# A change to a kernel

A Trainium2 kernel in raw Bass. Each change is traced through the code before it is run; then its result is given, and at the end why.

## The inputs

The reference program's inputs, by name, type and shape:

~~~text
x: float32 [12500, 128]
src: int32 [200000]
dst: int32 [200000]
edge_attr_64: float32 [200000, 64]
L0_gnn_W1: float32 [256, 128]
L0_gnn_b1: float32 [128]
L0_gnn_W2: float32 [128, 1]
L0_gnn_b2: float32 [1]
L0_gnn_Wl: float32 [128, 128]
L0_gnn_bl: float32 [128]
L1_gnn_W1: float32 [320, 128]
L1_gnn_b1: float32 [128]
L1_gnn_ln_g: float32 [128]
L1_gnn_ln_b: float32 [128]
L1_gnn_W2: float32 [128, 128]
L1_gnn_b2: float32 [128]
L1_gnn_gate_w: float32 [64, 1]
L1_gnn_gate_b: float32 [1]
L1_gnn_W_ih: float32 [384, 128]
L1_gnn_b_ih: float32 [384]
L1_gnn_W_hh: float32 [384, 128]
L1_gnn_b_hh: float32 [384]
~~~

## The kernel

This version passes the check below. Parts that the changes do not touch are left out, as marked.

~~~python
from contextlib import ExitStack, contextmanager
import concourse.bass as bass
from concourse import mybir
from concourse.alu_op_type import AluOpType as ALU
ACT = mybir.ActivationFunctionType
F32 = mybir.dt.float32
BF16 = mybir.dt.bfloat16
I32 = mybir.dt.int32
I16 = mybir.dt.int16
P = 128
N = 12500
E = 200000
D = 128
DE = 64
TILES = -(-N // P)
LASTROWS = N - (TILES - 1) * P
CHUNKS = -(-E // P)
BLOCKS = -(-(CHUNKS + TILES - 1) // P)
STEPS = BLOCKS * P
G = 8
R = 4
GROUPS = STEPS // G
BODIES = GROUPS // R
# ... lines 24 to 28 left out
LOW = (1 << 14) - 1
PAD = BASE | (LOW << 14)
assert N <= LOW and EP * EC == E and BODIES * R * G == STEPS and E % P == 64
# ... lines 32 to 39 left out
    def sem(name):
        held.append(nc.alloc_semaphore(name))
        return held[-1]
# ... lines 43 to 48 left out
def constants_stage(nc, s, ins):
    with nc.Block() as block:
# ... lines 51 to 58 left out
        def _(dve):
# ... lines 60 to 64 left out
            dve.tensor_scalar(s.minus_part[:, :], s.part_i[:, 0:1], -1.0, None, ALU.mult)
# ... lines 66 to 77 left out
            dve.tensor_scalar(s.sign[:, 1:8], s.bit[:, 0:7], -2.0, 1.0, ALU.mult, ALU.add)
# ... lines 79 to 81 left out
            dve.tensor_tensor(s.flip[:, 0:8], s.sign[:, 0:8], s.sign[:, 1:9], ALU.mult)
def weights_work(nc, s, ins, ctx, turn):
    sb = lambda name, shape, dt: ctx.enter_context(nc.sbuf_tensor(name, shape, dt))
    sem = s.sem
# ... lines 86 to 97 left out
    w_in, zeroed, chain = sem("weights_in"), sem("w_zeroed"), sem("w_chain")
# ... lines 99 to 103 left out
    def load(sp):
        w1 = ins["L1_gnn_W1"]
        sp.wait_ge(zeroed, 1)
# ... lines 107 to 138 left out
    def clear(dve):
        dve.memset(raw[:, 2:4, :], 0.0).then_inc(zeroed, 1)
        dve.memset(long[:, 3 * D:4 * D], 0.0)
    def centre(dve):
# ... lines 143 to 145 left out
        dve.tensor_scalar(mean[:, :], total[:, :], 1.0 / D, None, ALU.mult).then_inc(chain, 1)
# ... lines 147 to 151 left out
    def copy_turned(dve):
# ... lines 153 to 157 left out
        dve.tensor_tensor(u[:, :], u_ps[:, 0:1], b2[:, :], ALU.add).then_inc(copied, 1)
        dve.tensor_tensor(long[:, 4 * D:6 * D], bi[:, 0:2 * D], bh[:, 0:2 * D], ALU.add)
# ... lines 160 to 200 left out
    _, before, adds, _, left = sort_plan()[-1]
# ... lines 202 to 204 left out
def sort_on_vector(dve, keys, flip, sort_dve, sort_evac, beside={}):
# ... lines 206 to 209 left out
    for n, (e, before, adds, at, left) in enumerate(sort_plan()):
# ... lines 211 to 229 left out
        if e[0] == "flip":
            for q in range(4):
                dve.tensor_scalar(quarter(b, q), quarter(a, q), flip[:, e[1]:e[1] + 1], None,
                                  ALU.mult).then_inc(sort_dve, 1)
# ... lines 234 to 244 left out
    for e, before, adds, at, left in sort_plan():
# ... lines 246 to 257 left out
    for e, before, adds, at, left in sort_plan():
# ... lines 259 to 264 left out
def prepare_stage(nc, s, ins):
    with ExitStack() as ctx:
        sb = lambda name, shape, dt: ctx.enter_context(nc.sbuf_tensor(name, shape, dt))
        sem = s.sem
        keys = [sb("keys_even", [P, ROW], F32), sb("keys_odd", [P, ROW], F32)]
        src_i = sb("src_i", [P, EC], I32)
        dst_i = sb("dst_i", [P, EC], I32)
        dkey = sb("dkey", [P, EC], I32)
        dst_next = sb("dst_next", [P, EC], I32)
        padkey = sb("padkey", [P, P], I32)
# ... lines 275 to 279 left out
        turn = ctx.enter_context(nc.psum_tensor("turn", [P, 16, P], F32))
        xtp = ctx.enter_context(nc.psum_tensor("xtp", [P, 2, 4, P], F32))
        abp = ctx.enter_context(nc.psum_tensor("abp", [P, 2, 2, 2 * D], F32))
        load_weights, store_weights, turn_weights, fold_weights, clear_weights, beside = weights_work(
            nc, s, ins, ctx, turn)
# ... lines 285 to 293 left out
        with nc.Block() as block:
            @block.sync
            def _(sp):
# ... lines 297 to 306 left out
                def load_x(i):
# ... lines 308 to 312 left out
                    if full == 1:
                        sp.wait_ge(x_pad, 1)
                        sp.dma_start(xs[0:LASTROWS, i % 4, 1, :],
                                     ins["x"][(TILES - 1) * P:N, :]).then_inc(x_in[i % 4], 16)
# ... lines 317 to 319 left out
                sp.dma_start(s.bx[0:N, D:2 * D], ins["x"][:, :]).then_inc(x_copied, 16)
# ... lines 321 to 333 left out
                for i in range(NG):
# ... lines 335 to 338 left out
                    out = s.bx[2 * i * P:(2 * i + full) * P, 0:D].rearrange("(t p) d -> p t d", p=P)
                    sp.dma_start(out, ab[:, i % 4, 0:full, :]).then_inc(b_out[i % 4], 16)
                    if full == 1:
                        sp.dma_start(s.bx[(TILES - 1) * P:N, 0:D],
# ... lines 343 to 348 left out
                sp.dma_start(s.keys0.rearrange("(p c) e -> p (c e)", p=P),
                             keys[left].bitcast(I32)[:, :]).then_inc(keys_out, 16)
# ... lines 351 to 402 left out
            def _(dve):
                clear_weights(dve)
                dve.memset(dst_next[:, :], LOW)
                dve.memset(s.falls[:, :], 0.0).then_inc(next_clear, 1)
                dve.memset(padkey[:, :], PAD)
                dve.memset(keys[1].bitcast(I32)[:, EC:ROW], PAD)
                dve.memset(keys[0].bitcast(I32)[:, :], PAD).then_inc(sort_dve, 1)
# ... lines 410 to 421 left out
                dve.tensor_tensor(keys[0].bitcast(I32)[0:EP, 0:EC], src_i[0:EP, :], dst_i[0:EP, :],
# ... lines 423 to 426 left out
                dve.scalar_tensor_tensor(dst_next[0:EP, :], dst_next[0:EP, :], 0, dst_i[0:EP, :],
                                         ALU.add, ALU.is_lt, accum_out=s.falls[0:EP, :])
                sort_on_vector(dve, keys, s.flip, sort_dve, sort_evac, beside)
def regroup_stage(nc, s, ins):
    with ExitStack() as ctx:
        sb = lambda name, shape, dt: ctx.enter_context(nc.sbuf_tensor(name, shape, dt))
        sem = s.sem
        keys = [sb("by_tile_even", [P, ROW], F32), sb("by_tile_odd", [P, ROW], F32)]
        src_i, dst_i, number = (sb(n, [P, EC], I32) for n in ("src_again", "dst_again", "edge_number"))
        tile = sb("edge_tile", [P, EC], I32)
        edge, key, features = sb("edge_idx", [P, 1], I32), sb("edge_key_rows", [P, 1], I32), sb("ef_rows", [P, DE], F32)
        turn = ctx.enter_context(nc.psum_tensor("turn_again", [P, 16, P], F32))
        count = ctx.enter_context(nc.psum_tensor("falls_counted", [P, 512], F32))
# ... lines 440 to 448 left out
        with nc.Block() as block:
            @block.sync
            def _(sp):
                with sp.If(unsorted(sp, mybir.EngineType.SP)):
# ... lines 453 to 458 left out
                    sp.dma_start(s.order.rearrange("(p c) a -> p (c a)", p=P),
                                 keys[1 - left].bitcast(I32)[:, :]).then_inc(order_out, 16)
# ... lines 461 to 499 left out
            def _(dve):
                dve.wait_ge(counted, 1)
                dve.tensor_scalar(s.unsorted[:, :], count[0:1, 0:1], 1.0, None, ALU.min).then_inc(flag_made, 1)
                with dve.If(unsorted(dve, mybir.EngineType.DVE)):
                    dve.memset(keys[1].bitcast(I32)[:, EC:ROW], BASE | ((1 << 25) - 1))
                    dve.memset(keys[0].bitcast(I32)[:, :], BASE | ((1 << 25) - 1)).then_inc(sort_dve, 1)
# ... lines 506 to 511 left out
                    dve.tensor_tensor(keys[0].bitcast(I32)[0:EP, 0:EC], tile[0:EP, :], number[0:EP, :],
                                      ALU.bitwise_or).then_inc(sort_dve, 1)
                    dve.tensor_scalar(dst_i[0:EP, :], dst_i[0:EP, :], 14, BASE, ALU.logical_shift_left,
                                      ALU.bitwise_or).then_inc(keyed, 1)
                    dve.wait_ge(keyed, 2)
                    dve.tensor_tensor(dst_i[0:EP, :], dst_i[0:EP, :], src_i[0:EP, :],
                                      ALU.bitwise_or).then_inc(keyed, 2)
                    sort_on_vector(dve, keys, s.flip, sort_dve, sort_evac)
                    dve.wait_ge(sort_dve, done)
                    dve.tensor_scalar(keys[1 - left].bitcast(I32)[:, :],
                                      keys[left].bitcast(I32)[:, :], (1 << 18) - 1, None,
                                      ALU.bitwise_and).then_inc(sort_dve, 1)
def schedule_stage(nc, s):
    LAYERS = (0, 1)
    with ExitStack() as ctx:
        def sb(name, shape, dt):
            return [ctx.enter_context(nc.sbuf_tensor(f"{name}_{l}", shape, dt)) for l in LAYERS]
        def sem(name):
            return [s.sem(f"{name}_{l}") for l in LAYERS]
        lastkey, ends_i = sb("lastkey", [P, BLOCKS], I32), sb("ends_i", [P, BLOCKS], I32)
        ends, ended = sb("ends", [P, BLOCKS], F32), sb("ended", [P, BLOCKS, TILES], BF16)
        final = sb("final_step", [P, 1], F32)
        past = sb("past", [P, STEPS], BF16)
        chunk_of = sb("chunk_of", [P, BLOCKS], I32)
        rows = sb("rows", [P, BLOCKS, P], I32)
        stepkey, side = sb("stepkey", [P, STEPS], F32), sb("side", [P, STEPS], I32)
        crow = sb("crow", [1, STEPS], F32)
        tile_i, edge_i = sb("tile_i", [1, STEPS], I16), sb("edge_i", [1, STEPS], I16)
        columns = sb("columns_sb", [P, GROUPS, 2, G], I32)
        side_rows = ctx.enter_context(nc.sbuf_tensor("side_rows", [P, BLOCKS, P], I32))
        place_rows = sb("place_rows_sb", [P, BLOCKS, P], BF16)
        counted = ctx.enter_context(nc.psum_tensor("counted", [P, 4, 512], F32))
        few = [ctx.enter_context(nc.psum_tensor(f"few_{l}", [P, 512], F32)) for l in LAYERS]
        turned = ctx.enter_context(nc.psum_tensor("keys_turned", [P, 2, 4, P], F32))
        last_in, chain, ended_made, ended_counted = sem("last_in"), sem("chain"), sem("ended"), sem("ended_counted")
        past_made, listed_up, counted_up = sem("past_made"), sem("listed_up"), sem("counted_up")
# ... lines 548 to 554 stand in the diff
            @block.sync
            def _(sp):
                for l, keys in enumerate((s.keys0, s.keys1)):
                    view = keys[0:STEPS, :].rearrange("(p j) e -> p j e", j=BLOCKS)[:, :, P - 1:P]
                    with nc.allow_non_contiguous_dma(reason="one key of each chunk"):
                        sp.dma_start(lastkey[l][:, :].rearrange("p (j a) -> p j a", a=1), view).then_inc(last_in[l], 16)
                for l in LAYERS:
                    sp.wait_ge(tiles_made[l], 1)
                    sp.dma_start(s.tile_of[l][:, :], tile_i[l][:, :]).then_inc(stored[l], 16)
# ... lines 564 to 570 stand in the diff
                                 place_rows[l][:, :, :]).then_inc(stored[l], 16)
                for l in LAYERS:
                    sp.wait_ge(stored[l], 16 * (3 + l))
            @block.gpsimd
            def _(pool):
                for l, keys in enumerate((s.keys0, s.keys1)):
                    pool.wait_ge(chunk_made[l], 1)
                    for b in range(BLOCKS):
                        pool.indirect_dma_start(
                            out=rows[l][:, b, :], out_offset=None, in_=keys[:, :],
                            in_offset=bass.IndirectOffsetOnAxis(ap=chunk_of[l][:, b:b + 1], axis=0),
                        ).then_inc(rows_in[l], 16)
            @block.tensor
            def _(pe):
                for l in LAYERS:
                    pe.wait_ge(ended_made[l], 1)
                    for j in range(BLOCKS):
                        last = nc.tensor.matmul(few[l][0:TILES, 0:1], ended[l][:, j, :], s.ones_b[:, 0:1],
                                                start=(j == 0), stop=(j == BLOCKS - 1))
                    last.then_inc(ended_counted[l], 1)
                for l in LAYERS:
                    pe.wait_ge(past_made[l], 1)
                    for b in range(BLOCKS):
                        last = nc.tensor.matmul(few[l][:, b:b + 1], past[l][0:TILES, b * P:(b + 1) * P],
                                                s.ones_b[0:TILES, 0:1], start=True, stop=True)
                    last.then_inc(listed_up[l], 1)
                for l in LAYERS:
                    if l:
                        pe.wait_ge(made[0], 1 + len(widths))
                    for b, w in enumerate(widths):
                        last = nc.tensor.matmul(counted[:, b, 0:w], s.ones_b[0:TILES, :],
                                                past[l][0:TILES, b * 512:b * 512 + w], start=True, stop=True)
                    last.then_inc(counted_up[l], 1)
# ... lines 604 to 613 left out
            def _(dve):
                for l in LAYERS:
# ... lines 616 to 619 left out
                    dve.tensor_scalar(ends[l][:, :], ends_i[l][:, :], float(TILES - 1), None,
                                      ALU.min).then_inc(chain[l], 1)
                    dve.wait_ge(chain[l], 2)
                    for j in range(BLOCKS):
                        last = dve.tensor_scalar(ended[l][:, j, :], s.lane_f[:, 0:TILES], ends[l][:, j:j + 1], None,
                                                 ALU.is_ge)
                    last.then_inc(ended_made[l], 1)
                for l in LAYERS:
                    dve.wait_ge(ended_counted[l], 1)
                    dve.tensor_tensor(final[l][0:TILES, :], few[l][0:TILES, 0:1], s.part_f[0:TILES, 0:1],
                                      ALU.add).then_inc(chain[l], 1)
# ... lines 631 to 635 left out
                    dve.tensor_tensor(chunk_of[l][:, :], s.lane_step[:, :], few[l][:, 0:BLOCKS],
                                      ALU.subtract).then_inc(chunk_made[l], 1)
                for l in LAYERS:
                    dve.wait_ge(counted_up[l], 1)
                    for b, w in enumerate(widths):
                        cut = slice(b * 512, b * 512 + w)
                        last = dve.tensor_copy(tile_i[l][:, cut], counted[0:1, b, 0:w])
                        if l == 1:
                            dve.tensor_tensor(crow[l][:, cut], s.step_f[0:1, cut], counted[0:1, b, 0:w],
                                              ALU.subtract).then_inc(chain[l], 1)
                    last.then_inc(tiles_made[l], 1)
                    if l == 1:
                        dve.wait_ge(chain[l], 3 + len(widths))
                        dve.tensor_scalar(edge_i[l][:, :], crow[l][:, :], 2.0, float((E - P) // 64),
                                          ALU.mult, ALU.min).then_inc(tiles_made[l], 1)
                    for n, (b, e) in enumerate(quads):
                        n += l * len(quads)
                        dve.wait_ge(turned_up, n + 1)
                        dve.tensor_copy(stepkey[l][:, b * P:e * P],
                                        turned[:, n % 2].rearrange("p k e -> p (k e)")[:, 0:(e - b) * P]
                                        ).then_inc(evac, 1)
                    dve.wait_ge(evac, (l + 1) * len(quads))
                    dve.tensor_scalar(columns[l][:, :, 0, :],
                                      stepkey[l].bitcast(I32).rearrange("p (g k) -> p g k", k=G), LOW, None,
                                      ALU.bitwise_and).then_inc(made[l], 1)
                    dve.tensor_scalar(side[l][:, :], stepkey[l].bitcast(I32)[:, :], 14, LOW,
                                      ALU.logical_shift_right, ALU.bitwise_and).then_inc(chain[l], 1)
                    dve.wait_ge(chain[l], 4 + l * len(widths))
                    for b, w in enumerate(widths):
                        cut = slice(b * 512, b * 512 + w)
                        groups = slice(b * 512 // G, (b * 512 + w) // G)
                        last = dve.scalar_tensor_tensor(
                            columns[l].bitcast(F32)[:, groups, 1, :],
# ... lines 669 to 674 stand in the diff
                    dve.tensor_scalar(side_rows[:, :, :], rows[l][:, :, :], 14, LOW,
                                      ALU.logical_shift_right, ALU.bitwise_and).then_inc(rows_made[l], 1)
                    dve.wait_ge(rows_made[l], 1)
                    tile = few[l][:, 0:BLOCKS].rearrange("p (b a) -> p b a", a=1).to_broadcast([P, BLOCKS, P])
                    dve.scalar_tensor_tensor(place_rows[l][:, :, :], tile, -float(P), side_rows[:, :, :],
                                             ALU.mult, ALU.add).then_inc(rows_made[l], 1)
def loop_groups(engine, steps, lead):
    for q in range(R):
        steps(q, q, 0)
    with engine.Fori(1, BODIES) as o:
        for q in range(R):
            steps(o * R + q, q, o)
    for q in range(lead):
        steps(GROUPS + q, q, BODIES)
def has(g, back):
    return not isinstance(g, int) or 0 <= g - back < GROUPS
def used(g, n):
    return not isinstance(g, int) or g >= n
def edge_stage0(nc, s, ins):
    W = D + 1
    with ExitStack() as ctx:
        sb = lambda name, shape, dt: ctx.enter_context(nc.sbuf_tensor(name, shape, dt))
        ps = lambda name, shape, dt: ctx.enter_context(nc.psum_tensor(name, shape, dt))
        sem = s.sem
        cols = [sb(f"cols{q}", [P, 2, G], I32) for q in range(R)]
        spread = [sb(f"spread{q}", [P, G * P], BF16) for q in range(R)]
        bx = [sb(f"bxrows{q}", [P, G, 2 * D + 1], F32) for q in range(R)]
        hotT = [sb(f"hotT{i}", [P, G * P], F32) for i in range(2)]
        hotw = [sb(f"hotw{i}", [P, G, P], F32) for i in range(2)]
        h = sb("h", [P, G, D], F32)
        off, off_made = sb("off", [P, G * P], F32), sem("off_made")
        logit = sb("logit", [P, 2, G], F32)
        sig = sb("sig", [P, 2, G], F32)
# ... lines 708 to 713 left out
        w_in, zeroed, steps_in = sem("w2_in"), sem("zeroed"), sem("steps_in")
# ... lines 715 to 722 left out
        acc = s.acc
        with nc.Block() as block:
            @block.sync
            def _(sp):
                def load_cols(g, q):
                    sp.dma_start(cols[q][:, :, :].rearrange("p a k -> p (a k)"),
                                 s.columns[0].rearrange("p g a k -> p (g a k)")[:, bass.ds(g * (2 * G), 2 * G)]
                                 ).then_inc(cols_in[q], 16)
                def load_spread(g, q):
                    row = s.place_rows[0].rearrange("s e -> (s e)").rearrange("(a n) -> a n", a=1)
                    sp.dma_start(spread[q][:, :], row[:, bass.ds(g * (G * P), G * P)].to_broadcast([P, G * P])
                                 ).then_inc(spread_in[q], 16)
                for q in range(R):
                    load_cols(q, q)
                sp.dma_start(tile_of[:, :], s.tile_of[0][:, :]).then_inc(steps_in, 16)
                for q in range(R):
                    load_spread(q, q)
                with nc.allow_non_contiguous_dma(reason="a row for every partition"):
                    sp.dma_start(w2[:, :], ins["L0_gnn_W2"].rearrange("d a -> a d").to_broadcast([P, D])
                                 ).then_inc(w_in, 16)
                    sp.dma_start(b2[:, :], ins["L0_gnn_b2"].rearrange("(a d) -> a d", a=1).to_broadcast([P, 1])
                                 ).then_inc(w_in, 16)
                with sp.Fori(1, BODIES) as o:
                    for q in range(R):
                        sp.wait_ge(hotT_made, (o - 1) * R + q + 1)
                        sp.sem_inc(sp_go, 1)
                        load_spread(o * R + q, q)
                        sp.wait_ge(hotw_made, (o - 1) * (2 * R) + 2 * q + 2)
                        sp.sem_inc(sp_go, 1)
                        sp.wait_ge(rows_in[q], o * (16 * G))
                        sp.sem_inc(sp_go, 1)
                        load_cols(o * R + q, q)
# ... lines 755 to 767 stand in the diff
                with pool.Fori(1, BODIES) as o:
                    for q in range(R):
                        pool.wait_ge(cols_in[q], o * 16 + 16)
                        pool.wait_ge(scattered, (o - 1) * (2 * R) + 2 * q + 2)
                        pool.sem_inc(issue, 1)
# ... lines 773 to 779 stand in the diff
                        par = q % 2
                        tiles = load_values(nc, mybir.EngineType.PE, tile_of[0:1, bass.ds(g * G, G)], TILES - 1)
                        pe.wait_ge(hotT_made, g + 1)
                        for half in range(2):
                            if used(g, 1):
                                pe.wait_ge(pre_used, g * 2 + half - 1)
                            for k in range(4 * half, 4 * half + 4):
                                last = nc.tensor.matmul(pre[:, k, :], hotT[par][:, k * P:(k + 1) * P],
                                                        s.near[:, bass.ds(tiles[k], 1), :], start=True, stop=True)
                            last.then_inc(pre_made, 1)
                    if has(g, 1):
                        v = (q - 1) % R
                        for half in range(2):
                            pe.wait_ge(hotw_made, g * 2 + half - 1)
                            if used(g, 2):
                                pe.wait_ge(added, g * G + 4 * half - 12)
                            for k in range(4 * half, 4 * half + 4):
                                last = nc.tensor.matmul(out[:, k // 2, k % 2, 0:W], hotw[v % 2][:, k, :],
                                                        bx[v][:, k, D:D + W], start=True, stop=True)
                            last.then_inc(scattered, 1)
                loop_groups(pe, steps, 1)
# ... lines 801 to 807 stand in the diff
                        act.wait_ge(spread_in[q], o * 16 + 16)
                        if used(g, 1):
                            act.wait_ge(hotT_made, g)
                        act.sem_inc(act_go, 1)
                        nc.scalar.activation(off[:, :], spread[q][:, :], ACT.Square,
                                             bias=s.minus_part[:, 0:1]).then_inc(off_made, 1)
                        act.wait_ge(off_made, g + 1)
                        if used(g, 2):
                            act.wait_ge(pre_made, g * 2 - 2)
                        act.sem_inc(act_go, 1)
                        nc.scalar.activation(hotT[par][:, :], off[:, :], ACT.Relu, bias=s.one[:, 0:1],
                                             scale=-1.0).then_inc(hotT_made, 1)
                    if has(g, 1):
                        act.wait_ge(dotted, g)
                        if used(g, 3):
                            act.wait_ge(mask_made, g - 2)
                        act.sem_inc(act_go, 1)
                        nc.scalar.activation(sig[:, other, :], logit[:, other, :], ACT.Sigmoid,
                                             bias=b2[:, 0:1]).then_inc(sig_made, 1)
                        act.wait_ge(sig_made, g)
                        if used(g, 3):
                            act.wait_ge(hotw_made, g * 2 - 4)
                        act.sem_inc(act_go, 1)
                        nc.scalar.activation(mask[:, other, :], sig[:, other, :], ACT.Identity,
                                             bias=tiny[:, 0:1]).then_inc(mask_made, 1)
                loop_groups(act, steps, 1)
            @block.vector
            def _(dve):
                dve.memset(tiny[:, :], 1e-30)
# ... lines 837 to 843 stand in the diff
                        v = (q - 1) % R
                        dve.wait_ge(rows_in[v], o * (16 * G) + (0 if q == 0 else 16 * G))
                        if used(g, 2):
                            dve.wait_ge(dotted, g - 1)
                        for half in range(2):
                            dve.wait_ge(pre_made, g * 2 + half - 1)
                            cut = slice(4 * half, 4 * half + 4)
                            dve.tensor_tensor(h[:, cut, :], pre[:, cut, :], bx[v][:, cut, 0:D],
                                              ALU.add).then_inc(pre_used, 1)
                        if used(g, 3):
                            dve.wait_ge(sig_made, g - 2)
                        for half in range(2):
                            dve.wait_ge(pre_used, g * 2 + half - 1)
                            for k in range(4 * half, 4 * half + 4):
                                last = dve.scalar_tensor_tensor(h[:, k, :], h[:, k, :], 0.0, w2[:, :], ALU.max,
                                                                ALU.mult, accum_out=logit[:, other, k:k + 1])
                        last.then_inc(dotted, 1)
                    if has(g, 2):
                        tiles = load_values(nc, mybir.EngineType.DVE, tile_of[0:1, bass.ds((g - 2) * G, G)], TILES - 1)
                    if has(g, 1):
                        dve.wait_ge(mask_made, g)
                    for k in range(G):
                        if has(g, 2):
                            if k % 4 == 0:
                                dve.wait_ge(scattered, g * 2 + k // 4 - 3)
                            if used(g, 3) or k:
                                dve.wait_ge(added, g * G - 2 * G + k)
                            there = acc[:, bass.ds(tiles[k], 1), 0:W]
                            dve.tensor_tensor(there, there, out[:, k // 2, k % 2:k % 2 + 1, 0:W],
                                              ALU.add).then_inc(added, 1)
                        if has(g, 1):
                            last = dve.scalar_tensor_tensor(hotw[other][:, k, :], s.lane[:, :],
                                                            cols[v].bitcast(F32)[:, 1, k:k + 1],
                                                            mask[:, other, k:k + 1].to_broadcast([P, P]),
                                                            ALU.is_equal, ALU.mult)
# ... lines 879 to 896 left out
def node_stage0(nc, s, ins):
    U = 4
    LEAD, FIRST = 8, 12
    with ExitStack() as ctx:
        sb = lambda name, shape, dt: ctx.enter_context(nc.sbuf_tensor(name, shape, dt))
        ps = lambda name, shape: ctx.enter_context(nc.psum_tensor(name, shape, F32))
        sem = s.sem
# ... lines 904 to 926 left out
        with nc.Block() as block:
            @block.sync
            def _(sp):
# ... lines 930 to 933 left out
                def move(i, store, table, tile, done):
                    if isinstance(i, int) and i == PAIRS - 1:
                        a = table[2 * i * P:(2 * i + 1) * P, :].rearrange("(t p) d -> p t d", p=P)
                        b = table[(TILES - 1) * P:N, :]
# ... lines 938 to 1056 left out
            def _(dve):
                sums = acc[:, :, D]
                dve.memset(eps[:, :], 1e-5)
                dve.tensor_scalar(half[:, :], sums, 0.0, 0.5, ALU.is_gt, ALU.mult).then_inc(chain, 1)
                dve.tensor_scalar(den[:, :], sums, 1e-9, None, ALU.add).then_inc(chain, 1)
                dve.wait_ge(chain, 2)
                dve.reciprocal(has[:, :], den[:, :]).then_inc(chain, 1)
                dve.tensor_scalar(kx[:, :], half[:, :], -1.0, 1.0, ALU.mult, ALU.add)
                dve.wait_ge(chain, 3)
                dve.tensor_tensor(ka[:, :], half[:, :], has[:, :], ALU.mult).then_inc(factors, 1)
                dve.wait_ge(factors, 1)
                def steps(i, u, o):
                    if runs(i, 2):
# ... lines 1070 to 1073 left out
                        dve.scalar_tensor_tensor(y[v][:, :, :].rearrange("p t d -> p (t d)"),
                                                 y_ps[:, v % 2, 0:2 * D], 0.0,
                                                 x[v][:, :, :].rearrange("p t d -> p (t d)"),
                                                 ALU.max, ALU.add).then_inc(y_sum, 1)
# ... lines 1078 to 1087 left out
                    if runs(i, 3):
# ... lines 1089 to 1093 left out
                        for t in range(2):
                            last = dve.tensor_scalar(x1[v][:, t, :], y[v][:, t, :], mv[v][:, t, 0:1],
                                                     rstd[v][:, t:t + 1], ALU.subtract, ALU.mult)
# ... lines 1097 to 1104 left out
                    if runs(i, 0):
# ... lines 1106 to 1110 left out
                        for t in range(2):
                            last = dve.scalar_tensor_tensor(mixed[u][:, t, :], x[u][:, t, :],
                                                            kx[:, bass.ds(i * 2 + t, 1)], scaled[u][:, t, :],
                                                            ALU.mult, ALU.add)
                        last.then_inc(mixed_made, 1)
                run_pairs(dve, steps, LEAD, FIRST)
def edge_stage1(nc, s, ins):
    W = D + 1
    with ExitStack() as ctx:
        sb = lambda name, shape, dt: ctx.enter_context(nc.sbuf_tensor(name, shape, dt))
        ps = lambda name, shape, dt: ctx.enter_context(nc.psum_tensor(name, shape, dt))
        sem = s.sem
        step_rows = sb("step_rows1", [2, STEPS], I16)
        tile_of, edge_of = step_rows[0:1, :], step_rows[1:2, :]
        cols = [sb(f"cols1_{q}", [P, 2, G], I32) for q in range(R)]
        spread = [sb(f"spread1_{q}", [P, G * P], BF16) for q in range(2)]
        crows = [sb(f"crows{q}", [P, G, W], F32) for q in range(R)]
# ... lines 1128 to 1130 left out
        w1e2 = sb("w1e2", [P, 2, W], F32)
        hotw = [sb(f"hotw1_{i}", [P, G, P], F32) for i in range(2)]
        h = [sb(f"h1_{i}", [P, G, W], F32) for i in range(2)]
        z = [sb(f"z{i}", [P, G, W], F32) for i in range(2)]
# ... lines 1135 to 1143 left out
        w_in, zeroed, steps_in, negated = sem("w1_in"), sem("zeroed1"), sem("steps1_in"), sem("negated")
# ... lines 1145 to 1156 left out
        slot = [(k // 3, (k % 3) * W) for k in range(G)]
        with nc.Block() as block:
            @block.sync
            def _(sp):
                def load_cols(g, q):
                    sp.dma_start(cols[q][:, :, :].rearrange("p a k -> p (a k)"),
                                 s.columns[1].rearrange("p g a k -> p (g a k)")[:, bass.ds(g * (2 * G), 2 * G)]
# ... lines 1164 to 1178 left out
                sp.wait_ge(zeroed, 1)
                for half in range(2):
                    there = slice(half * DE, (half + 1) * DE)
                    sp.dma_start(w1e2[there, half, 0:D], s.w1e[:, :]).then_inc(w_in, 16)
                    sp.dma_start(w1e2[there, half, D:W], ins["L1_gnn_gate_w"]).then_inc(w_in, 16)
                sp.wait_ge(steps_in, 32)
                def load_features(g, q, features):
                    edges = load_values(nc, mybir.EngineType.SP, edge_of[0:1, bass.ds(g * G, G)], (E - P) // 64)
                    for k in range(G):
                        sp.dma_start(ef[q][:, k, :],
                                     features[bass.ds(edges[k] * 64, P), :]).then_inc(ef_in[q], 16)
                def load_all(features):
                    for q in range(R):
                        load_features(q, q, features)
                    for q in range(2, R):
                        sp.wait_ge(hotT_made, q - 1)
                        load_spread(q, q)
                    with sp.Fori(1, BODIES) as o:
                        for q in range(R):
                            sp.wait_ge(ef_turned, (o - 1) * R + q + 1)
                            sp.sem_inc(sp_go, 1)
                            load_features(o * R + q, q, features)
                            sp.wait_ge(hotT_made, (o - 1) * R + q + 3)
                            sp.sem_inc(sp_go, 1)
                            load_spread(o * R + q, q)
                            sp.wait_ge(hotw_made, (o - 1) * (2 * R) + 2 * q + 2)
                            sp.sem_inc(sp_go, 1)
                            sp.wait_ge(rows_in[q], o * (16 * G))
                            sp.sem_inc(sp_go, 1)
                            load_cols(o * R + q, q)
                regrouped = load_values(nc, mybir.EngineType.SP, s.unsorted[0:1, 0:1], 1)[0]
                with sp.If(regrouped):
                    load_all(s.grouped_features)
                with sp.Else():
                    load_all(ins["edge_attr_64"])
            @block.gpsimd
            def _(pool):
                pool.wait_ge(zeroed, 1)
# ... lines 1217 to 1229 stand in the diff
                with pool.Fori(1, BODIES) as o:
                    for q in range(R):
                        pool.wait_ge(cols_in[q], o * 16 + 16)
                        pool.wait_ge(pre_used, (o - 1) * (2 * R) + 2 * q + 2)
                        pool.sem_inc(issue, 1)
                        gather(q)
            @block.tensor
            def _(pe):
                pe.wait_ge(steps_in, 32)
                pe.wait_ge(w_in, 16 * 7)
                pe.wait_ge(zeroed, R + 3)
                pe.wait_ge(added, 1)
                def steps(g, q, o):
                    if has(g, 0):
                        pe.wait_ge(ef_in[q], o * (16 * G) + 16 * G)
                        if used(g, 1):
                            pe.wait_ge(efT_made, g)
                        for k in range(G // 2):
                            last = nc.tensor.transpose(efT_ps[:, k, :],
                                                       ef[q][:, 2 * k:2 * k + 2, :].rearrange("p a d -> p (a d)"),
                                                       s.ident_f[:, :])
                        last.then_inc(ef_turned, 1)
                    if has(g, 1):
                        par = (q - 1) % 2
                        tiles = load_values(nc, mybir.EngineType.PE, tile_of[0:1, bass.ds((g - 1) * G, G)], TILES - 1)
                        pe.wait_ge(efT_made, g)
                        pe.wait_ge(hotT_made, g)
                        for half in range(2):
                            if used(g, 2):
                                pe.wait_ge(pre_used, g * 2 + half - 3)
                            for k in range(4 * half, 4 * half + 4):
                                nc.tensor.matmul(pre[:, k // 2, k % 2, 0:W], efT[par][:, k // 2, :],
# ... lines 1262 to 1265 left out
                    if has(g, 3):
                        par = (q - 3) % 2
                        for k in range(G):
# ... lines 1269 to 1274 left out
                            last = nc.tensor.matmul(out[:, bank, at:at + W], hotw[par][:, k, :], z[par][:, k, :],
# ... lines 1276 to 1328 left out
            def _(dve):
                dve.memset(w1e2[:, :, :], 0.0).then_inc(zeroed, 1)
                dve.memset(eps[:, :], 1e-5)
                dve.memset(acc[:, :, 0:W], 0.0).then_inc(added, 1)
                dve.wait_ge(w_in, 16 * 7)
                dve.wait_ge(steps_in, 32)
                dve.tensor_scalar(neg_b[:, :], neg_b[:, :], -1.0, None, ALU.mult).then_inc(negated, 1)
                dve.tensor_scalar(gb[:, :], gb[:, :], -1.0, None, ALU.mult).then_inc(negated, 1)
                dve.wait_ge(negated, 2)
                dve.wait_ge(zeroed, R + 3)
                spread_b = neg_b[:, :].rearrange("p (a d) -> p a d", a=1).to_broadcast([P, 4, D])
                def steps(g, q, o):
                    par, other = q % 2, 1 - q % 2
                    if has(g, 1):
# ... lines 1343 to 1348 left out
                        for half in range(2):
                            dve.wait_ge(pre_made, g * 2 + half - 1)
                            cut = slice(4 * half, 4 * half + 4)
                            dve.tensor_tensor(h[other][:, cut, :],
                                              pre.rearrange("p b t d -> p (b t) d")[:, cut, 0:W],
                                              crows[p1][:, cut, :], ALU.add).then_inc(pre_used, 1)
# ... lines 1355 to 1358 left out
                    for k in range(G):
                        if has(g, 2):
                            last = dve.scalar_tensor_tensor(z[par][:, k, 0:D], h[par][:, k, 0:D],
                                                            rstd[:, par, k:k + 1], ln_g[:, :], ALU.mult, ALU.mult)
                            if k % 4 == 3:
                                last.then_inc(scaled, 1)
                        if has(g, 3):
# ... lines 1366 to 1369 left out
                            place = acc[:, bass.ds(tiles[k], 1), 0:W]
                            dve.tensor_tensor(place, place, out[:, bank:bank + 1, at:at + W],
                                              ALU.add).then_inc(added, 1)
# ... lines 1373 to 1377 left out
                    if has(g, 2):
                        v = (q - 2) % R
                        dve.wait_ge(gates_made, g - 1)
                        for k in range(G):
                            last = dve.scalar_tensor_tensor(hotw[par][:, k, :], s.lane[:, :],
                                                            cols[v].bitcast(F32)[:, 1, k:k + 1],
                                                            gate[:, par, k:k + 1].to_broadcast([P, P]),
                                                            ALU.is_equal, ALU.mult)
                            if k % 4 == 3:
                                last.then_inc(hotw_made, 1)
                    if has(g, 1):
# ... lines 1389 to 1391 left out
                        dve.tensor_scalar(eg1[:, other, :], eg[:, other, :], 1.0, None, ALU.add).then_inc(eg1_made, 1)
# ... lines 1393 to 1395 left out
def node_stage1(nc, s, ins, result):
    with ExitStack() as ctx:
        sb = lambda name, shape, dt: ctx.enter_context(nc.sbuf_tensor(name, shape, dt))
        ps = lambda name, shape: ctx.enter_context(nc.psum_tensor(name, shape, F32))
        sem = s.sem
# ... lines 1401 to 1418 left out
        aug_ps = ctx.enter_context(nc.psum_tensor("aug_ps", [P, 2, 1024], BF16))
# ... lines 1420 to 1434 left out
        CHUNK = 14
# ... lines 1436 to 1439 left out
        with nc.Block() as block:
            @block.sync
            def _(sp):
# ... lines 1443 to 1447 left out
                def steps(i, u, o):
# ... lines 1449 to 1451 left out
                    if isinstance(i, int) and i == PAIRS - 1:
# ... lines 1453 to 1455 left out
                        sp.dma_start(x[u][0:LASTROWS, 1, :], s.x1[(TILES - 1) * P:N, :]).then_inc(x_in[u], 16)
# ... lines 1457 to 1466 left out
                sp.dma_start(result[(TILES - 1) * P:N, :], acc[0:LASTROWS, TILES - 1, 0:D]).then_inc(stored, 16)
# ... lines 1468 to 1522 left out
            def _(act):
# ... lines 1524 to 1549 left out
                with act.Fori(0, STORES) as c:
                    for t in range(ON_VECTOR, CHUNK):
                        place = acc[:, bass.ds(c * CHUNK + t, 1), 0:D]
                        last = nc.scalar.activation(place, place, ACT.Identity,
# ... lines 1554 to 1557 left out
            def _(dve):
# ... lines 1559 to 1572 left out
                def steps(i, u, o):
                    par, other = u % 2, 1 - u % 2
                    if runs(i, 4):
# ... lines 1576 to 1579 left out
                        dve.tensor_tensor(kept[par][:, :, :], xi[:, :, :], new[par][:, :, :],
                                          ALU.add).then_inc(kept_made, 1)
                    if runs(i, 3):
                        dve.wait_ge(gates, i - 2)
                        dve.wait_ge(n_made, i - 2)
                        dve.tensor_tensor(t1[other][:, :, :], rz[other][:, :, 0:D], n_ps[:, other, :, D:2 * D],
                                          ALU.mult).then_inc(t1_made, 1)
                    if runs(i, 4):
                        dve.wait_ge(diff_made, i - 3)
                        dve.tensor_tensor(diff[par][:, :, :], rz[par][:, :, D:2 * D], diff[par][:, :, :],
                                          ALU.mult).then_inc(zd_made, 1)
                    if runs(i, 3):
# ... lines 1592 to 1594 left out
                        dve.tensor_tensor(t2[other][:, :, :], t1[other][:, :, :], n_ps[:, other, :, 0:D],
                                          ALU.add).then_inc(t2_made, 1)
                    if runs(i, 4):
                        dve.wait_ge(zd_made, i - 3)
                        dve.tensor_tensor(acc[:, bass.ds((i - 4) * 2, 2), 0:D], kept[par][:, :, :],
                                          diff[par][:, :, :], ALU.add).then_inc(y_made, 1)
# ... lines 1601 to 1617 left out
                dve.tensor_tensor(shift[:, :], mv[:, :, 0], rstd[:, :], ALU.mult).then_inc(rstd_made, 1)
                dve.wait_ge(rstd_made, 2)
                dve.tensor_scalar(shift[:, :], shift[:, :], -1.0, None, ALU.mult).then_inc(rstd_made, 1)
                with dve.Fori(0, STORES) as c:
                    for t in range(ON_VECTOR):
                        place = acc[:, bass.ds(c * CHUNK + t, 1), 0:D]
                        last = dve.tensor_scalar(place, place, mv[:, bass.ds(c * CHUNK + t, 1), 0:1],
                                                 rstd[:, bass.ds(c * CHUNK + t, 1)], ALU.subtract, ALU.mult)
# ... lines 1626 to 1629 left out
def program(nc, ins, out):
    with ExitStack() as ctx:
        s = Shared()
        sb = lambda name, shape, dt: ctx.enter_context(nc.sbuf_tensor(name, shape, dt))
        sem = lambda name: ctx.enter_context(nc.semaphore(name))
# ... lines 1635 to 1639 left out
        s.columns = [nc.dram_tensor(f"columns{l}", (P, GROUPS, 2, G), I32).ap() for l in range(2)]
        s.place_rows = [nc.dram_tensor(f"place_rows{l}", (STEPS, P), BF16).ap() for l in range(2)]
        s.const_i, s.const_f = sem("const_i"), sem("const_f")
        s.keys0 = nc.dram_tensor("keys0", (KEYROWS, P), I32).ap()
        s.keys1 = nc.dram_tensor("keys1", (STEPS, P), I32).ap()
        s.falls, s.unsorted = sb("falls", [P, 1], F32), sb("unsorted", [1, 1], I32)
        s.edge_key = nc.dram_tensor("edge_key", (E, 1), I32).ap()
        s.order = nc.dram_tensor("order", (KEYROWS * P, 1), I32).ap()
        s.grouped_features = nc.dram_tensor("grouped_features", (E, DE), F32).ap()
        s.bx = nc.dram_tensor("bx", (N, 2 * D), F32).ap()
        s.x1 = nc.dram_tensor("x1", (N, D), F32).ap()
        s.c = nc.dram_tensor("c", (N, D), F32).ap()
# ... lines 1652 to 1656 left out
        with ExitStack() as early:
            s.sem = early.enter_context(part_semaphores(nc))
            brief = lambda name, shape, dt: early.enter_context(nc.sbuf_tensor(name, shape, dt))
            s.lane_i, s.part_i = brief("lane_i", [P, P], I32), brief("part_i", [P, P], I32)
            s.lane_f, s.part_f = brief("lane_f", [P, P], F32), brief("part_f", [P, P], F32)
            s.ones_b = brief("ones_b", [P, P], BF16)
            s.lane_step_i, s.lane_step = brief("lane_step_i", [P, BLOCKS], I32), brief("lane_step", [P, BLOCKS], F32)
            s.bit, s.sign, s.flip = brief("bit", [P, 8], I32), brief("sign", [P, 9], F32), brief("flip", [P, 8], F32)
            s.step_i = early.enter_context(nc.sbuf_tensor("step_i", [P, STEPS], I32))
            s.step_f = early.enter_context(nc.sbuf_tensor("step_f", [P, STEPS], F32))
# ... lines 1667 to 1670 left out
        with ExitStack() as late:
            s.acc = late.enter_context(nc.sbuf_tensor("acc", [P, TILES, D + 1], F32))
# ... lines 1673 to 1675 left out
            s.sem = lambda name: late.enter_context(nc.semaphore(name))
            edge_stage1(nc, s, ins)
            node_stage1(nc, s, ins, out)
def kernel(**inputs):
# ... lines 1680 to 1689 left out
    out = nc.dram_tensor("out_0", (N, D), _mybir.dt.float32, kind="ExternalOutput").ap()
# ... lines 1691 to 1693 left out
~~~

## The check

Each version is built for the chip and then run in the instruction-level simulator with its race detector on. The run must end, and the outputs must be finite and agree with the reference within bounds. A version can fail by a data race, a semaphore race, a deadlock, NaN or inf, wrong values, a read of memory that it has not written, or a refusal by the build. The simulator fills memory that was never written with NaN and refuses most reads of bytes that still belong to an earlier tile.

## Change 1, to the kernel above

~~~diff
--- before.py
+++ after.py
@@ -548,7 +548,9 @@
         chunk_made, rows_in, tiles_made, made, stored = (
             sem("chunk_made"), sem("rows_in"), sem("tiles_made"), sem("made"), sem("stored"))
         turned_up, evac = s.sem("turned_up"), s.sem("evac")
-        rows_made = sem("rows_made")
+        rows_made, bounded = sem("rows_made"), sem("bounded")
+        low = ctx.enter_context(nc.sbuf_tensor("in_tile", [P, GROUPS, G], F32))
+        beyond = ctx.enter_context(nc.sbuf_tensor("beyond", [P, GROUPS, G], I32))
         widths = [min(512, STEPS - 512 * b) for b in range(-(-STEPS // 512))]
         quads = [(b, min(b + 4, BLOCKS)) for b in range(0, BLOCKS, 4)]
         with nc.Block() as block:
@@ -564,7 +566,7 @@
                 sp.wait_ge(tiles_made[1], 2)
                 sp.dma_start(s.edge_of[:, :], edge_i[1][:, :]).then_inc(stored[1], 16)
                 for l in LAYERS:
-                    sp.wait_ge(made[l], 1 + len(widths))
+                    sp.wait_ge(made[l], 2 + len(widths))
                     sp.dma_start(s.columns[l][:, :, :, :], columns[l][:, :, :, :]).then_inc(stored[l], 16)
                     sp.wait_ge(rows_made[l], 2)
                     sp.dma_start(s.place_rows[l].rearrange("(b p) e -> p b e", p=P),
@@ -669,6 +671,17 @@
                             counted[:, b, 0:w].rearrange("p (g k) -> p g k", k=G), -float(P),
                             side[l][:, cut].rearrange("p (g k) -> p g k", k=G), ALU.mult, ALU.add)
                         last.then_inc(made[l], 1)
+                    dve.wait_ge(made[l], 1 + len(widths))
+                    place, index = columns[l].bitcast(F32)[:, :, 1, :], columns[l][:, :, 0, :]
+                    dve.tensor_scalar(low[:, :, :], place, 0.0, None, ALU.is_ge).then_inc(bounded[l], 1)
+                    dve.wait_ge(bounded[l], 1)
+                    dve.scalar_tensor_tensor(low[:, :, :], place, float(P - 1), low[:, :, :], ALU.is_le,
+                                             ALU.mult).then_inc(bounded[l], 1)
+                    dve.wait_ge(bounded[l], 2)
+                    dve.tensor_scalar(beyond[:, :, :], low[:, :, :], -float(LOW + 1), float(LOW + 1), ALU.mult,
+                                      ALU.add).then_inc(bounded[l], 1)
+                    dve.wait_ge(bounded[l], 3)
+                    dve.tensor_tensor(index, index, beyond[:, :, :], ALU.add).then_inc(made[l], 1)
                     dve.wait_ge(rows_in[l], 16 * BLOCKS)
                     if l == 1:
                         dve.wait_ge(rows_made[0], 2)
@@ -755,13 +768,16 @@
             @block.gpsimd
             def _(pool):
                 for q in range(R):
+                    nc.gpsimd.memset(bx[q][:, :, 0:2 * D], 0.0).then_inc(zeroed, 1)
                     nc.gpsimd.memset(bx[q][:, :, 2 * D:2 * D + 1], 1.0).then_inc(zeroed, 1)
                 def gather(q):
                     for k in range(G):
                         pool.indirect_dma_start(
                             out=bx[q][:, k, 0:2 * D], out_offset=None, in_=s.bx[:, :],
                             in_offset=bass.IndirectOffsetOnAxis(ap=cols[q][:, 0, k:k + 1], axis=0),
+                            bounds_check=N - 1, oob_is_err=False,
                         ).then_inc(rows_in[q], 16)
+                pool.wait_ge(zeroed, 2 * R)
                 for q in range(R):
                     pool.wait_ge(cols_in[q], 16)
                     gather(q)
@@ -773,7 +789,7 @@
                         gather(q)
             @block.tensor
             def _(pe):
-                pe.wait_ge(zeroed, R + 1)
+                pe.wait_ge(zeroed, 2 * R + 1)
                 pe.wait_ge(steps_in, 16)
                 def steps(g, q, o):
                     if has(g, 0):
@@ -801,7 +817,7 @@
             @block.scalar
             def _(act):
                 act.wait_ge(w_in, 32)
-                act.wait_ge(zeroed, R + 1)
+                act.wait_ge(zeroed, 2 * R + 1)
                 def steps(g, q, o):
                     par, other = q % 2, 1 - q % 2
                     if has(g, 0):
@@ -837,7 +853,7 @@
                 dve.memset(acc[:, :, 0:W], 0.0).then_inc(zeroed, 1)
                 dve.wait_ge(w_in, 32)
                 dve.wait_ge(steps_in, 16)
-                dve.wait_ge(zeroed, R + 1)
+                dve.wait_ge(zeroed, 2 * R + 1)
                 def steps(g, q, o):
                     par, other = q % 2, 1 - q % 2
                     if has(g, 1):
@@ -1217,13 +1233,15 @@
                 for i in range(2):
                     nc.gpsimd.memset(z[i][:, :, D:W], 1.0).then_inc(zeroed, 1)
                 for q in range(R):
-                    nc.gpsimd.memset(crows[q][:, :, D:W], 0.0).then_inc(zeroed, 1)
+                    nc.gpsimd.memset(crows[q][:, :, :], 0.0).then_inc(zeroed, 1)
                 def gather(q):
                     for k in range(G):
                         pool.indirect_dma_start(
                             out=crows[q][:, k, 0:D], out_offset=None, in_=s.c[:, :],
                             in_offset=bass.IndirectOffsetOnAxis(ap=cols[q][:, 0, k:k + 1], axis=0),
+                            bounds_check=N - 1, oob_is_err=False,
                         ).then_inc(rows_in[q], 16)
+                pool.wait_ge(zeroed, R + 3)
                 for q in range(R):
                     pool.wait_ge(cols_in[q], 16)
                     gather(q)
~~~

### Trace

1. The diff, in order.
 - Schedule setup: new per-layer semaphores `bounded`; new SBUF tensors `low` F32 and `beyond` I32, each [128, 208, 8], shared by both layers.
 - Schedule sync: the wait on `made[l]` before storing `columns[l]` goes from `1 + len(widths)` to `2 + len(widths)`.
 - Schedule vector: four added instructions, three incrementing `bounded[l]` and one incrementing `made[l]`; they read slot 1 of `columns[l]` and rewrite slot 0.
 - Edge stage 0 pool: a zero memset of `bx[q]` columns 0:256 per q, `bounds_check=N - 1, oob_is_err=False` on the gather, and `pool.wait_ge(zeroed, 2 * R)`.
 - Edge stage 0 tensor, scalar, vector: the `zeroed` wait goes from R + 1 to 2R + 1.
 - Edge stage 1 pool: the memset covers all of `crows[q]`, the gather gets the bounds check, and `pool.wait_ge(zeroed, R + 3)` is added.

2. Numbers: TILES = 98, CHUNKS = 1563, BLOCKS = ceil(1660/128) = 13, STEPS = 1664, GROUPS = 208, R = 4, BODIES = 52. `widths` is [512, 512, 512, 128], so len is 4.

3. `made[l]` count: `columns` slot 0 gives 1, the four `last.then_inc(made[l], 1)` give 5, and the added `tensor_tensor` gives 6. Sync waits for 6, so the store follows the index rewrite. The tensor engine's `pe.wait_ge(made[0], 1 + len(widths))` waits for 5, which guards the `counted` banks. The new instructions do not read `counted`, and all six increments come from the vector queue, the sixth behind a wait for 5. Both thresholds keep their meaning.

4. Does the new vector chain read anything stale? `dve.wait_ge(made[l], 1 + len(widths))` covers slots 0 and 1. Then `bounded` 1 precedes the read of `low`, 2 precedes `beyond`, and 3 precedes the index add. The Trainium skill's VectorE page says the pipeline drain does not make a same-engine read-after-write safe; each such pair here has its semaphore wait. In layer 1, `low` is overwritten after layer 0's last reader reached `bounded[0]` = 3. Layer 0's index add reads `beyond`. Before layer 1's write, the vector queue has waited for `rows_made[0]` and many later completions on a strict FIFO. This closes.

5. Values: in the tile, `low` = 1, so `beyond` = -16384 + 16384 = 0. Outside, `low` = 0 and `beyond` = 16384. The largest index is 16383 + 16384 = 32767, exact in fp32. The I32 outputs are whole numbers. A row outside the tile gets an index of at least 16384 > 12499, while a row inside keeps its node. The operands are SBUF only, with strided views and matching [128, 208, 8] shapes, legal for VectorE.

6. Space: the two tensors add 2 × 6656 = 13312 bytes per partition. The printed schedule tensors come to about 118.7 KB before that, and the printed early tensors to about 16 KB. `s.near`, whose allocation is left out, would add about 50 KB if F32 [128, 98, 128]. That gives about 198 KB against roughly 213 KB usable. The full total cannot be formed; no overflow is shown.

7. What remains in a skipped row of `bx[q]`? On the first trip it holds zeros from the new memset; on later trips, those zeros or an earlier gathered row, both finite. `h`, `logit` and `mask` stay finite. `hotw` compares slot 1 with `s.lane`, so an out-of-tile row has weight 0 and contributes 0 × finite. Column 256 stays 1.0 because the gather writes only 0:256. Real rows are gathered as before.

8. Who increments `zeroed` in stage 0? Pool: for q = 0..3, a zero memset and a ones memset, each `.then_inc(zeroed, 1)`, making 8. Vector: `dve.memset(acc[:, :, 0:W], 0.0).then_inc(zeroed, 1)`, making 1. The total is 9, matching the waits for `2 * R + 1` on three engines, which need every increment and so are unambiguous.

9. Can the added `pool.wait_ge(zeroed, 2 * R)` be met in more than one way? It needs 8 of 9. One way is all eight pool memsets with vector not finished. Another is seven pool memsets plus the vector memset. The vector block starts with `dve.memset(tiny[:, :], 1e-30)` and then the `acc` memset, with no wait ahead of it. No pool instruction waits for vector before the memsets. So the vector increment can land anywhere among the pool increments, and 8 can be reached while pool's last memset is unfinished.

10. Does this also corrupt data? The eighth pool memset is the ones column of `bx[3]`, [:, :, 256:257], disjoint from the gather's 0:256. If completions stay in order, seven pool increments already include the zeroing of `bx[3]`. The Trainium skill's GPSIMD page says the cores are not a barrier between consecutive instructions, but each increment marks completion on all eight. The bytes are probably right, yet the wait no longer identifies a definite set of increments. That is exactly a wait that different increments can meet.

11. Stage 1, by contrast: `zeroed` gets 1 from `dve.memset(w1e2...)`, then pool starts with `pool.wait_ge(zeroed, 1)` before its 2 + 4 increments. The total is 7, and the new wait for R + 3 = 7 needs all of them. No cycle appears: the vector increment is the first in its block, before its waits. The full-width `crows[q]` memset keeps column 128 at 0 and gives skipped rows finite contents.

12. Do skipped rows starve `rows_in[q]`? The DMA page says all 16 engines post the SWDGE increment whatever the transfer shape; for indices out of bounds the Trainium skill does not say. Nothing printed shows a missing increment.

13. Forecast: the schedule arithmetic and its counts hold, and stage 1 closes. The stage 0 pool wait for 8 out of 9 unordered increments from two engines stands on the program's structure, whatever the timing. A semaphore race is the expected first report; a pass remains possible only if the detector overlooks that ambiguity.

Verdict before the run: it fails with a semaphore race (chance of passing: 14 in 100).

### Result

The version failed with a semaphore race.

~~~text
SemaphoreRace: Pool (I-4870) waits for semaphore $104 zeroed >= 8, which can be met by Pool (I-4861) (incremented it to 1), Pool (I-4862) (incremented it to 2), Pool (I-4863) (incremented it to 3), DVE (I-6055) (incremented it to 4), Pool (I-4864) (incremented it to 5), Pool (I-4865) (incremented it to 6), Pool (I-4866) (incremented it to 7), Pool (I-4867) (incremented it to 8) and also by Pool (I-4861) (incremented it to 1), Pool (I-4862) (incremented it to 2), Pool (I-4863) (incremented it to 3), Pool (I-4864) (incremented it to 5), Pool (I-4865) (incremented it to 6), Pool (I-4866) (incremented it to 7), Pool (I-4867) (incremented it to 8), Pool (I-4868) (incremented it to 9): on hardware the wait may pass after either.
~~~

## Trying a fix

Step 9 found this: Pool I-4870 waits for `zeroed >= 8` out of nine. The first set contains DVE I-6055 and omits Pool I-4868; the second reverses that. The added `pool.wait_ge(zeroed, 2 * R)` must count all nine. Stage 1's wait already counts all seven.

~~~diff
--- before.py
+++ after.py
@@ -778,5 +778,5 @@
                             bounds_check=N - 1, oob_is_err=False,
                         ).then_inc(rows_in[q], 16)
-                pool.wait_ge(zeroed, 2 * R)
+                pool.wait_ge(zeroed, 2 * R + 1)
                 for q in range(R):
                     pool.wait_ge(cols_in[q], 16)
~~~

Eight Pool memsets and one vector memset give exactly nine, so only the full set meets the wait. The vector increment precedes every printed vector wait, so no cycle appears. No space or count changes. What remains is anything the first report hid: the simulator's handling of skipped gather rows and their `rows_in` increments. A pass is likely. Chance of passing: 88 in 100.

The patched version passed the check.

The run confirms, in the simulator only and not on a chip, that waiting for all nine cures the fault. The cause's "must count all nine" is too strong: a separate semaphore for Pool's eight memsets would also serve. The patch keeps the whole change but gives up the overlap of Pool's first gathers with the `acc` memset, an order that the gathers do not need.

## Why change 1 failed

The rule, which lies behind the message: an increment that a wait for at least a count leaves out is safe when it is ordered after the wait, or after the increments that the wait counted. Neither held here. Before the change Pool had no wait on `zeroed` in stage 0, its gathers wrote no byte that the memsets wrote, and the other engines waited for the full total.

On a chip the early pass leaves out at most the last-completing increment. If Pool increments land in issue order, that is either the vector memset of `acc` or the ones column `bx[3][:, :, 2 * D:2 * D + 1]`; the gather into `0:2 * D` touches neither, and the other engines wait for 9. Harm is then unlikely, but nothing run here shows whether the completions of the eight Q7 cores keep that order.

The trace in hindsight. The trace's forecast was right, and steps 8 and 9 decided it. Step 10's reading that the bytes are "probably right" rests on Pool completions staying in order, which the result does not test. Step 6 guessed at an allocation left out, and its total was not formed. The patched version differs from the failing one only in this wait, so its pass settles the doubts of steps 6 and 12 for build and simulator: the space suffices and skipped rows do not starve `rows_in`. It also contains the `bounded` chain of step 4 and the wait for 7 of 7 in step 11.

To carry over. When a change adds increments to a semaphore that two engines raise and adds a wait on it, count every increment from both engines: a threshold below the total can be ambiguous unless every increment it leaves out is ordered after the wait or after the increments that the wait counted.
